# A change to a kernel

A Trainium2 kernel in Tile. Each change is traced through the code before it is run; then its result is given, and at the end why.

## The inputs

The reference program's inputs, by name, type and shape:

~~~text
x: float32 [128, 64, 128]
ctx_1024: float32 [128, 64, 128]
mask_Bx1x1xS2_if1: int32 [128, 1, 1, 64]
g_xattn: float32 [2]
g_ffn: float32 [2]
L0_xattn_Wq: float32 [128, 128]
L0_xattn_bq: float32 [128]
L0_xattn_Wk: float32 [128, 128]
L0_xattn_bk: float32 [128]
L0_xattn_Wv: float32 [128, 128]
L0_xattn_bv: float32 [128]
L0_xattn_Wo: float32 [128, 128]
L0_xattn_bo: float32 [128]
L0_ffn_router_w: float32 [8, 128]
L0_ffn_W1: float32 [8, 128, 512]
L0_ffn_b1: float32 [8, 512]
L0_ffn_W2: float32 [8, 512, 128]
L0_ffn_b2: float32 [8, 128]
L1_xattn_Wv: float32 [8, 8]
L1_xattn_Wk: float32 [8, 8]
L1_xattn_Wq: float32 [8, 8]
L1_xattn_Wo: float32 [128, 128]
L1_xattn_bo: float32 [128]
L1_ffn_gate_w: float32 [128, 4]
L1_ffn_gate_b: float32 [4]
L1_ffn_dp_w1: float32 [128, 64]
L1_ffn_dp_b1: float32 [64]
L1_ffn_dp_w2: float32 [64, 1]
L1_ffn_dp_b2: float32 [1]
L1_ffn_ew1: float32 [4, 128, 256]
L1_ffn_eb1: float32 [4, 256]
L1_ffn_ew2: float32 [4, 256, 128]
L1_ffn_eb2: float32 [4, 128]
~~~

## The kernel

This version passes the check below.

~~~python
from contextlib import ExitStack
import concourse.bass as bass
import concourse.tile as tile
from concourse import mybir
from concourse.masks import make_identity
from concourse._compat import with_exitstack
F32 = mybir.dt.float32
I32 = mybir.dt.int32
AF = mybir.ActivationFunctionType
ALU = mybir.AluOpType
AX = mybir.AxisListType
PSUM = bass.MemoryType.PSUM
P = 128
S = 64
H = 16
HD = 8
G = 512
NT = G // P
E0, F0 = 8, 512
E1, F1 = 4, 256
EPS = 1e-5
NEG = -1e20
@with_exitstack
def tile_gated_cross_attention(ctx: ExitStack, tc: tile.TileContext, a: dict, out: bass.AP):
    nc = tc.nc
    x_d = a["x"].rearrange("b s d -> (b s) d")
    c_d = a["ctx_1024"].rearrange("b s d -> (b s) d")
    m_d = a["mask_Bx1x1xS2_if1"].rearrange("b o q s -> b (o q s)")
    o_d = out.rearrange("b s d -> (b s) d")
    n_groups = x_d.shape[0] // G
    const = ctx.enter_context(tc.tile_pool(name="const", bufs=1))
    io = ctx.enter_context(tc.tile_pool(name="io", bufs=3))
    grp = ctx.enter_context(tc.tile_pool(name="grp", bufs=2))
    att = ctx.enter_context(tc.tile_pool(name="att", bufs=3))
    sml = ctx.enter_context(tc.tile_pool(name="sml", bufs=3))
    ps_s = ctx.enter_context(tc.tile_pool(name="ps_s", bufs=2, space=PSUM))
    ps_t = ctx.enter_context(tc.tile_pool(name="ps_t", bufs=1, space=PSUM))
    ps_av = ctx.enter_context(tc.tile_pool(name="ps_av", bufs=2, space=PSUM))
    ps_mm = ctx.enter_context(tc.tile_pool(name="ps_mm", bufs=2, space=PSUM))
    ps_y = ctx.enter_context(tc.tile_pool(name="ps_y", bufs=1, space=PSUM))
    def mm_tile(name):
        return ps_mm.tile([P, G], F32, tag="mm", name=name)
    def load_group(g):
        rows = bass.ts(g, G)
        xt = io.tile([P, NT, P], F32, tag="x", name=f"x_{g}")
        nc.sync.dma_start(out=xt, in_=x_d[rows, :].rearrange("(t p) d -> p t d", p=P))
        ct = io.tile([P, NT, P], F32, tag="c", name=f"c_{g}")
        nc.sync.dma_start(out=ct, in_=c_d[rows, :].rearrange("(t p) d -> p t d", p=P))
        mi = io.tile([P, NT, S], I32, tag="mi", name=f"mi_{g}")
        for j in range(2):
            src = m_d[2 * NT * g : 2 * NT * (g + 1), :].rearrange("(t j) k -> j t k", j=2)[j]
            nc.sync.dma_start(out=mi[S * j : S * (j + 1)], in_=src.partition_broadcast(S))
        return xt, ct, mi
    ident = const.tile([P, P], F32, name="ident")
    make_identity(nc, ident)
    ahead = {0: load_group(0)}
    def column(name, n=P):
        t = const.tile([P, 1], F32, name=f"col_{name}")
        if n < P:
            nc.gpsimd.memset(t, 0.0)
        nc.sync.dma_start(out=t[:n], in_=a[name].rearrange("(p o) -> p o", o=1))
        return t
    def row(name, n=P):
        t = const.tile([P, n], F32, name=f"row_{name}")
        nc.sync.dma_start(out=t, in_=a[name].partition_broadcast(P))
        return t
    def square(name):
        t = const.tile([P, P], F32, name=f"w_{name}")
        nc.sync.dma_start(out=t, in_=a[name])
        return t
    def transposed(src, n, name):
        pt = mm_tile(f"pt_{name}")
        nc.tensor.transpose(pt[:, :n], src, ident[:n, :n])
        t = const.tile([P, n], F32, name=f"tr_{name}")
        nc.vector.tensor_copy(t, pt[:, :n])
        return t
    wq0, wk0, wv0, wo0 = (square(f"L0_xattn_{w}") for w in ("Wq", "Wk", "Wv", "Wo"))
    bq0, bk0 = column("L0_xattn_bq"), column("L0_xattn_bk")
    bv0, bo0 = row("L0_xattn_bv"), row("L0_xattn_bo")
    bo1 = row("L1_xattn_bo")
    gates = const.tile([P, 4], F32, name="gates")
    nc.sync.dma_start(out=gates[:, 0:2], in_=a["g_xattn"].partition_broadcast(P))
    nc.sync.dma_start(out=gates[:, 2:4], in_=a["g_ffn"].partition_broadcast(P))
    tg = const.tile([P, 4], F32, name="tg")
    nc.scalar.activation(tg, gates, AF.Tanh)
    tg_att = (tg[:, 0:1], tg[:, 1:2])
    tg_ffn = (tg[:, 2:3], tg[:, 3:4])
    w1 = const.tile([P, E0, F0], F32, name="w1")
    w2 = const.tile([P, E0, F0 // P, P], F32, name="w2")
    for e in range(E0):
        nc.gpsimd.dma_start(out=w1[:, e, :], in_=a["L0_ffn_W1"][e])
        nc.gpsimd.dma_start(out=w2[:, e], in_=a["L0_ffn_W2"][e].rearrange("(c f) d -> f c d", f=P))
    ew1 = const.tile([P, E1, F1], F32, name="ew1")
    nc.gpsimd.dma_start(out=ew1, in_=a["L1_ffn_ew1"].rearrange("e d f -> d e f"))
    ew2 = const.tile([P, E1, F1 // P, P], F32, name="ew2")
    nc.gpsimd.dma_start(out=ew2, in_=a["L1_ffn_ew2"].rearrange("e (c f) d -> f e c d", f=P))
    own = const.tile([P, H], F32, name="own")
    nc.vector.tensor_reduce(own, ident.rearrange("p (h d) -> p h d", d=HD), AX.X, ALU.add)
    own4 = const.tile([P, 4], F32, name="own4")
    nc.vector.tensor_reduce(own4, own.rearrange("p (q r) -> p r q", r=4), AX.X, ALU.add)
    bk4 = const.tile([P, 4], F32, name="bk4")
    nc.vector.tensor_scalar(bk4, own4, bk0, None, ALU.mult)
    nc.vector.tensor_scalar(bo0, bo0, tg_att[0], None, ALU.mult)
    nc.vector.tensor_scalar(bo1, bo1, tg_att[1], None, ALU.mult)
    mhalf = const.tile([P, NT], F32, name="mhalf")
    nc.gpsimd.memset(mhalf, -0.5)
    before = const.tile([P, E0, E0], F32, name="before")
    nc.gpsimd.memset(before, 0.0)
    for e in range(1, E0):
        nc.gpsimd.memset(before[:, e, 0:e], 1.0)
    rep = const.tile([HD, H, HD], F32, name="rep")
    nc.vector.tensor_copy(rep, ident[0:HD, 0:HD].unsqueeze(1).to_broadcast([HD, H, HD]))
    def block_diagonal(name):
        wt = const.tile([HD, HD], F32, name=f"wt_{name}")
        nc.sync.dma_start(out=wt, in_=a[name].rearrange("e d -> d e"))
        pr = mm_tile(f"pr_{name}")
        nc.tensor.matmul(pr[:, :HD], rep.rearrange("p h d -> p (h d)"), wt, start=True, stop=True)
        pc = const.tile([P, HD], F32, name=f"pc_{name}")
        nc.vector.tensor_copy(pc, pr[:, :HD])
        t = const.tile([P, H, HD], F32, name=f"bd_{name}")
        nc.vector.tensor_tensor(
            t, pc.unsqueeze(1).to_broadcast([P, H, HD]), own.unsqueeze(2).to_broadcast([P, H, HD]), ALU.mult
        )
        return t.rearrange("p h d -> p (h d)")
    wq1, wk1, wv1 = (block_diagonal(f"L1_xattn_{w}") for w in ("Wq", "Wk", "Wv"))
    wo1 = transposed(square("L1_xattn_Wo"), P, "wo1")
    def even_odd(src, name):
        t = const.tile([P, 2, S], F32, name=f"eo_{name}")
        nc.vector.tensor_copy(
            t.rearrange("p j (a d) -> p a j d", d=HD), src.rearrange("p (a j d) -> p a j d", j=2, d=HD)
        )
        return t
    wv0, wv1, bv0 = even_odd(wv0, "wv0"), even_odd(wv1, "wv1"), even_odd(bv0, "bv0")
    def rows_of(name, n, src):
        t = const.tile([n, src.shape[-1]], F32, name=f"rows_{name}")
        nc.sync.dma_start(out=t, in_=src)
        return t
    rw = transposed(rows_of("rw", E0, a["L0_ffn_router_w"]), E0, "rw")
    b1c = transposed(rows_of("b1", E0 * F0 // P, a["L0_ffn_b1"].rearrange("e (c f) -> (e c) f", f=P)), E0 * F0 // P, "b1")
    b2r = rows_of("b2", E0, a["L0_ffn_b2"])
    eb1c = transposed(rows_of("eb1", E1 * F1 // P, a["L1_ffn_eb1"].rearrange("e (c f) -> (e c) f", f=P)), E1 * F1 // P, "eb1")
    eb2r = rows_of("eb2", E1, a["L1_ffn_eb2"])
    gw = const.tile([P, E1], F32, name="gw")
    nc.sync.dma_start(out=gw, in_=a["L1_ffn_gate_w"])
    gb = row("L1_ffn_gate_b", E1)
    dpb2 = row("L1_ffn_dp_b2", 1)
    dpw1 = const.tile([P, P], F32, name="dpw1")
    nc.gpsimd.memset(dpw1, 0.0)
    nc.sync.dma_start(out=dpw1[:, 0 : P // 2], in_=a["L1_ffn_dp_w1"])
    dpb1 = column("L1_ffn_dp_b1", P // 2)
    dpw2 = const.tile([P, 1], F32, name="dpw2")
    nc.gpsimd.memset(dpw2, 0.0)
    nc.sync.dma_start(out=dpw2[0 : P // 2], in_=a["L1_ffn_dp_w2"])
    VW = 2 * (HD + 1)
    vblks = []
    for i in range(4):
        v = const.tile([P, 4, H // 2, VW], F32, name=f"vblk{i}")
        nc.gpsimd.memset(v, 0.0)
        for j in range(2):
            c = j * (HD + 1) + HD
            nc.gpsimd.memset(v[S * j : S * (j + 1), :, :, c : c + 1], 1.0)
        vblks.append(v)
    count = [0]
    def turned(src, name, pool, tag):
        pt = mm_tile(f"pt_{name}")
        for t in range(NT):
            nc.tensor.transpose(pt[:, bass.ts(t, P)], src[:, t, :], ident)
        r = pool.tile([P, G], F32, tag=tag, name=name)
        nc.scalar.copy(r, pt)
        return r
    def normed(xt, name):
        st = sml.tile([P, NT, 6], F32, tag="st", name=f"st_{name}")
        mv = sml.tile([P, NT, 2], F32, tag="mv", name=f"mv_{name}")
        for t in range(NT):
            nc.vector.bn_stats(st[:, t, :], xt[:, t, :])
        for t in range(NT):
            nc.vector.bn_aggr(mv[:, t, :], st[:, t, :])
        var = sml.tile([P, NT], F32, tag="var", name=f"var_{name}")
        nc.vector.tensor_scalar(var, mv[:, :, 1], EPS, None, ALU.add)
        rstd = sml.tile([P, NT], F32, tag="rstd", name=f"rstd_{name}")
        nc.gpsimd.tensor_tensor(rstd, var, mhalf, ALU.pow)
        xn = grp.tile([P, NT, P], F32, tag="xn", name=f"xn_{name}")
        for t in range(NT):
            nc.vector.tensor_scalar(
                xn[:, t, :], xt[:, t, :], mv[:, t, 0:1], rstd[:, t : t + 1], ALU.subtract, ALU.mult
            )
        return turned(xn, f"xnT_{name}", grp, "xnT")
    def attention(l, g, xt, cT, neg):
        name = f"{l}_{g}"
        wq, wk, wv, wo = ((wq0, wk0, wv0, wo0), (wq1, wk1, wv1, wo1))[l]
        scale = float(1.0 / (HD if l == 0 else P) ** 0.5)
        xT = normed(xt, f"a{name}")
        xb = grp.tile([P, NT, P], F32, tag="xb", name=f"xb_{name}")
        nc.gpsimd.tensor_tensor(
            xb, xt, (bo0, bo1)[l].unsqueeze(1).to_broadcast([P, NT, P]), ALU.add
        )
        pq = mm_tile(f"pq_{name}")
        nc.tensor.matmul(pq, wq, xT, start=True, stop=True)
        qT = grp.tile([P, G], F32, tag="qT", name=f"qT_{name}")
        if l == 0:
            nc.vector.tensor_scalar(qT, pq, bq0, None, ALU.add)
        else:
            nc.vector.tensor_copy(qT, pq)
        pk = mm_tile(f"pk_{name}")
        nc.tensor.matmul(pk, wk, cT, start=True, stop=True)
        kb = grp.tile([P, G // S, 4, S], F32, tag="kb", name=f"kb_{name}")
        pk3 = pk.rearrange("p (b k) -> p b k", k=S)
        for r in range(4):
            if r % 2:
                nc.scalar.activation(
                    kb[:, :, r, :], pk3, AF.Identity,
                    bias=bk4[:, r : r + 1] if l == 0 else 0.0, scale=own4[:, r : r + 1],
                )
            elif l == 0:
                nc.vector.tensor_scalar(kb[:, :, r, :], pk3, bk0, own4[:, r : r + 1], ALU.add, ALU.mult)
            else:
                nc.vector.tensor_scalar(kb[:, :, r, :], pk3, own4[:, r : r + 1], None, ALU.mult)
        x1 = grp.tile([P, NT, P], F32, tag=f"xa{l}", name=f"xa_{name}")
        for u in range(2):
            un = f"{name}_{u}"
            pv = mm_tile(f"pv_{un}")
            vb = vblks[count[0] % len(vblks)]
            count[0] += 1
            for j in range(2):
                half = slice(S * j, S * (j + 1))
                for b in range(4):
                    nc.tensor.matmul(
                        pv[half, bass.ts(b, S)], cT[:, bass.ts(4 * u + b, S)], wv[:, j, :], start=True, stop=True
                    )
                got = pv[half, : 4 * S].rearrange("p (b a d) -> p b a d", b=4, d=HD)
                dst = vb[half, :, :, j * (HD + 1) : j * (HD + 1) + HD]
                if l == 0:
                    nc.vector.tensor_tensor(
                        dst, got,
                        bv0[half, j, :].rearrange("p (a d) -> p a d", d=HD).unsqueeze(1)
                        .to_broadcast([S, 4, H // 2, HD]), ALU.add,
                    )
                else:
                    nc.vector.tensor_copy(dst, got)
            av = [ps_av.tile([P, H // 2, 2 * VW], F32, tag="av", name=f"av_{un}_{p}") for p in range(2)]
            for q in range(4):
                rows = slice(32 * q, 32 * (q + 1))
                sc = ps_s.tile([P, 2, 4, S], F32, tag="sc", name=f"sc_{un}_{q}")
                for p in range(2):
                    for j in range(2):
                        b = 4 * u + 2 * p + j
                        nc.tensor.matmul(
                            sc[S * j : S * (j + 1), p].rearrange("p h k -> p (h k)"),
                            qT[rows, bass.ts(b, S)],
                            kb[rows, b].rearrange("p h k -> p (h k)"),
                            start=True, stop=True,
                        )
                src = sc
                if l == 1:
                    src = att.tile([P, 2, 4, S], F32, tag="scm", name=f"scm_{un}_{q}")
                    nc.vector.tensor_tensor(
                        src, sc, neg[:, 2 * u : 2 * u + 2, :].unsqueeze(2).to_broadcast([P, 2, 4, S]), ALU.add
                    )
                src = src.rearrange("p c h k -> p (c h) k")
                mx = sml.tile([P, 8], F32, tag="mx", name=f"mx_{un}_{q}")
                nc.vector.tensor_reduce(mx, src, AX.X, ALU.max)
                sd = att.tile([P, 8, S], F32, tag="sd", name=f"sd_{un}_{q}")
                nc.vector.tensor_tensor(sd, src, mx.unsqueeze(2).to_broadcast([P, 8, S]), ALU.subtract)
                pt = ps_t.tile([P, 2, 2, P], F32, tag="pt", name=f"ptr_{un}_{q}")
                for c in range(4):
                    nc.tensor.transpose(
                        pt[:, c // 2, c % 2, :], sd[:, 2 * c : 2 * c + 2, :].rearrange("p h k -> p (h k)"), ident
                    )
                ex = att.tile([P, 2, 2, P], F32, tag="ex", name=f"ex_{un}_{q}")
                nc.scalar.activation(ex, pt, AF.Exp, scale=scale)
                for p in range(2):
                    for c in range(2):
                        nc.tensor.matmul(
                            av[p][:, 2 * q + c, :].rearrange("p (j n) -> p j n", j=2),
                            ex[:, p, c, :],
                            vb[:, 2 * p : 2 * p + 2, 2 * q + c, :],
                            start=True, stop=True,
                        )
            ot = att.tile([P, 2, P], F32, tag="ot", name=f"ot_{un}")
            rec = sml.tile([P, 2, H // 2, 2], F32, tag="rec", name=f"rec_{un}")
            for p in range(2):
                for j in range(2):
                    half = slice(S * j, S * (j + 1))
                    mine = av[p][half, :, VW * j : VW * (j + 1)].rearrange("p a (h n) -> p a h n", h=2)
                    nc.vector.reciprocal(rec[half, p], mine[:, :, :, HD])
                    nc.vector.tensor_tensor(
                        ot[half, p].rearrange("p (a h d) -> p a h d", h=2, d=HD),
                        mine[:, :, :, 0:HD],
                        rec[half, p].unsqueeze(3).to_broadcast([S, H // 2, 2, HD]), ALU.mult,
                    )
            po = mm_tile(f"po_{un}")
            for p in range(2):
                nc.tensor.transpose(po[:, bass.ts(p, P)], ot[:, p, :], ident)
            oT = att.tile([P, 2 * P], F32, tag="oT", name=f"oT_{un}")
            nc.scalar.copy(oT, po[:, : 2 * P])
            pw = mm_tile(f"pw_{un}")
            for p in range(2):
                nc.tensor.matmul(pw[:, bass.ts(p, P)], oT[:, bass.ts(p, P)], wo, start=True, stop=True)
            nc.vector.scalar_tensor_tensor(
                x1[:, 2 * u : 2 * u + 2, :].rearrange("p t d -> p (t d)"), pw[:, : 2 * P], tg_att[l],
                xb[:, 2 * u : 2 * u + 2, :].rearrange("p t d -> p (t d)"), ALU.mult, ALU.add,
            )
        return x1
    def ranks(lg, n, name):
        shape = [P, NT, n, n]
        of, other = lg.unsqueeze(3).to_broadcast(shape), lg.unsqueeze(2).to_broadcast(shape)
        gt = sml.tile(shape, F32, tag="gt", name=f"gt_{name}")
        nc.vector.tensor_tensor(gt, other, of, ALU.is_gt)
        eq = sml.tile(shape, F32, tag="eq", name=f"eq_{name}")
        nc.vector.tensor_tensor(eq, other, of, ALU.is_equal)
        for t in range(NT):
            nc.gpsimd.tensor_tensor(eq[:, t], eq[:, t], before[:, 0:n, 0:n], ALU.mult)
        nc.gpsimd.tensor_tensor(gt, gt, eq, ALU.add)
        rk = sml.tile([P, NT, n], F32, tag="rk", name=f"rk_{name}")
        nc.vector.tensor_reduce(rk, gt, AX.X, ALU.add)
        return rk
    def exponentials(lg, n, name):
        top = sml.tile([P, NT], F32, tag="top", name=f"top_{name}")
        nc.vector.tensor_reduce(top, lg, AX.X, ALU.max)
        ex = sml.tile([P, NT, n], F32, tag="gex", name=f"gex_{name}")
        nc.vector.tensor_tensor(ex, lg, top.unsqueeze(2).to_broadcast([P, NT, n]), ALU.subtract)
        nc.scalar.activation(ex, ex, AF.Exp)
        return ex
    def shares(ex, n, name, eps=0.0):
        z = sml.tile([P, NT], F32, tag="z", name=f"z_{name}")
        nc.vector.tensor_reduce(z, ex, AX.X, ALU.add)
        if eps:
            nc.vector.tensor_scalar(z, z, eps, None, ALU.add)
        nc.vector.reciprocal(z, z)
        nc.vector.tensor_tensor(ex, ex, z.unsqueeze(2).to_broadcast([P, NT, n]), ALU.mult)
    def router0(xT, name):
        pl = mm_tile(f"pl_{name}")
        for t in range(NT):
            nc.tensor.matmul(pl[:, bass.ts(t, E0)], xT[:, bass.ts(t, P)], rw, start=True, stop=True)
        lg = sml.tile([P, NT, E0], F32, tag="lg", name=f"lg_{name}")
        nc.vector.tensor_copy(lg.rearrange("p t e -> p (t e)"), pl[:, : NT * E0])
        w = exponentials(lg, E0, name)
        shares(w, E0, f"{name}_all")
        rk = ranks(lg, E0, name)
        nc.vector.scalar_tensor_tensor(w, rk, 2.0, w, ALU.is_lt, ALU.mult)
        shares(w, E0, f"{name}_top", 1e-8)
        return w
    def router1(xT, name):
        ph = mm_tile(f"pd_{name}")
        nc.tensor.matmul(ph, dpw1, xT, start=True, stop=True)
        hd = grp.tile([P, G], F32, tag="hd", name=f"hd_{name}")
        nc.vector.tensor_scalar(hd, ph, dpb1, 0.0, ALU.add, ALU.max)
        pl = mm_tile(f"pl_{name}")
        for t in range(NT):
            nc.tensor.matmul(pl[:, bass.ts(t, E1)], xT[:, bass.ts(t, P)], gw, start=True, stop=True)
        for t in range(NT):
            c = NT * E1 + t
            nc.tensor.matmul(pl[:, c : c + 1], hd[:, bass.ts(t, P)], dpw2, start=True, stop=True)
        lg = sml.tile([P, NT, E1], F32, tag="lg", name=f"lg_{name}")
        nc.vector.tensor_tensor(
            lg, pl[:, : NT * E1].rearrange("p (t e) -> p t e", e=E1),
            gb.unsqueeze(1).to_broadcast([P, NT, E1]), ALU.add,
        )
        z = sml.tile([P, NT], F32, tag="dz", name=f"dz_{name}")
        nc.vector.tensor_scalar(z, pl[:, NT * E1 : NT * E1 + NT], dpb2, None, ALU.add)
        na = sml.tile([P, NT], F32, tag="na", name=f"na_{name}")
        nc.vector.tensor_scalar(na, z, -1.0, None, ALU.mult)
        nc.vector.tensor_tensor(na, na, z, ALU.min)
        w = exponentials(lg, E1, name)
        nc.scalar.activation(na, na, AF.Exp)
        nc.scalar.activation(na, na, AF.Ln, bias=1.0)
        k = sml.tile([P, NT], F32, tag="k", name=f"k_{name}")
        nc.vector.scalar_tensor_tensor(k, z, 0.0, na, ALU.max, ALU.add)
        nc.vector.tensor_scalar(k, k, 0.5, 1.0 / 1.5, ALU.subtract, ALU.mult)
        nc.vector.tensor_scalar(k, k, 0.0, 1.0, ALU.max, ALU.min)
        nc.vector.tensor_scalar(k, k, 3.0, 1.0, ALU.mult, ALU.add)
        ge = sml.tile([P, NT], F32, tag="ge", name=f"ge_{name}")
        nc.vector.tensor_scalar(ge, k, 1.5, None, ALU.is_ge)
        nc.vector.scalar_tensor_tensor(ge, k, 2.5, ge, ALU.is_gt, ALU.add)
        nc.vector.scalar_tensor_tensor(ge, k, 3.5, ge, ALU.is_ge, ALU.add)
        rk = ranks(lg, E1, name)
        nc.vector.tensor_tensor(rk, rk, ge.unsqueeze(2).to_broadcast([P, NT, E1]), ALU.is_le)
        nc.vector.tensor_tensor(w, w, rk, ALU.mult)
        shares(w, E1, name)
        return w
    def experts(l, g, x1, wa, wb, ba, bb, n, f, func, router):
        name = f"f{l}_{g}"
        nf = f // P
        xT = normed(x1, name)
        w = router(xT, name)
        nc.vector.tensor_scalar(w, w, tg_ffn[l], None, ALU.mult)
        pwt = mm_tile(f"pwt_{name}")
        for t in range(NT):
            nc.tensor.transpose(pwt[:n, bass.ts(t, P)], w[:, t, :], ident)
        wT = grp.tile([n, G], F32, tag=f"wT{l}", name=f"wT_{name}")
        nc.vector.tensor_copy(wT, pwt[:n, :])
        pb = mm_tile(f"pb_{name}")
        for t in range(NT):
            nc.tensor.matmul(pb[:, bass.ts(t, P)], wT[:, bass.ts(t, P)], bb, start=True, stop=True)
        xf = x1.rearrange("p t d -> p (t d)")
        nc.vector.tensor_tensor(xf, pb, xf, ALU.add)
        for e in range(n):
            hT = grp.tile([P, nf, G], F32, tag=f"hT{l}", name=f"hT_{name}_{e}")
            for c in range(nf):
                ph = mm_tile(f"ph_{name}_{e}_{c}")
                nc.tensor.matmul(ph, wa[:, e, bass.ts(c, P)], xT, start=True, stop=True)
                i = e * nf + c
                nc.scalar.activation(hT[:, c, :], ph, func, bias=ba[:, i : i + 1])
            y = ps_y.tile([P, NT, P], F32, tag="y", name=f"y_{name}_{e}")
            for t in range(NT):
                for c in range(nf):
                    nc.tensor.matmul(
                        y[:, t, :], hT[:, c, bass.ts(t, P)], wb[:, e, c, :], start=(c == 0), stop=(c == nf - 1)
                    )
            for t in range(NT):
                nc.vector.scalar_tensor_tensor(
                    x1[:, t, :], y[:, t, :], w[:, t, e : e + 1], x1[:, t, :], ALU.mult, ALU.add
                )
        return x1
    for g in range(n_groups):
        xt, ct, mi = ahead.pop(g)
        if g + 1 < n_groups:
            ahead[g + 1] = load_group(g + 1)
        neg = grp.tile([P, NT, S], F32, tag="neg", name=f"neg_{g}")
        nc.vector.tensor_scalar(neg, mi, 0, NEG, ALU.is_equal, ALU.mult)
        cT = turned(ct, f"cT_{g}", grp, "cT")
        xt = attention(0, g, xt, cT, neg)
        xt = experts(0, g, xt, w1, w2, b1c, b2r, E0, F0, AF.Gelu_apprx_tanh, router0)
        xt = attention(1, g, xt, cT, neg)
        xt = experts(1, g, xt, ew1, ew2, eb1c, eb2r, E1, F1, AF.Relu, router1)
        nc.sync.dma_start(out=o_d[bass.ts(g, G), :].rearrange("(t p) d -> p t d", p=P), in_=xt)
_INS = [
    "x", "ctx_1024", "mask_Bx1x1xS2_if1", "g_xattn", "g_ffn",
    "L0_xattn_Wq", "L0_xattn_bq", "L0_xattn_Wk", "L0_xattn_bk", "L0_xattn_Wv", "L0_xattn_bv",
    "L0_xattn_Wo", "L0_xattn_bo",
    "L0_ffn_router_w", "L0_ffn_W1", "L0_ffn_b1", "L0_ffn_W2", "L0_ffn_b2",
    "L1_xattn_Wv", "L1_xattn_Wk", "L1_xattn_Wq", "L1_xattn_Wo", "L1_xattn_bo",
    "L1_ffn_gate_w", "L1_ffn_gate_b", "L1_ffn_dp_w1", "L1_ffn_dp_b1", "L1_ffn_dp_w2", "L1_ffn_dp_b2",
    "L1_ffn_ew1", "L1_ffn_eb1", "L1_ffn_ew2", "L1_ffn_eb2",
]
def kernel(**inputs):
    import numpy as np
    import concourse.bacc as bacc
    from concourse.bass_utils import run_bass_kernel_spmd
    nc = bacc.Bacc("TRN2", target_bir_lowering=False, num_devices=1)
    arrays, args = {}, {}
    for name in _INS:
        arr = np.ascontiguousarray(inputs[name])
        arrays[f"in_{name}"] = arr
        args[name] = nc.dram_tensor(f"in_{name}", arr.shape, mybir.dt.from_np(arr.dtype), kind="ExternalInput").ap()
    out = nc.dram_tensor("out_0", arrays["in_x"].shape, F32, kind="ExternalOutput").ap()
    with tile.TileContext(nc) as tc:
        tile_gated_cross_attention(tc, args, out)
    r = run_bass_kernel_spmd(nc, [arrays], core_ids=[0])
    return r.results[0]["out_0"]
~~~

## The check

Each version is built for the chip and then run in the instruction-level simulator with its race detector on. The run must end, and the outputs must be finite and agree with the reference within bounds. A version can fail by a data race, a semaphore race, a deadlock, NaN or inf, wrong values, a read of memory that it has not written, or a refusal by the build. The simulator fills memory that was never written with NaN and refuses most reads of bytes that still belong to an earlier tile. Tile gives a tile its slot at its first write; tiles of one tag take their slots in the order in which the code first writes them, while other ready work may be reordered; a deadlock over slots is found when the kernel is built. The race detector takes semaphore waits and drains, with what follows from them, as order. Queue order serves between TensorE's matmuls and transposes, except in the row-tile case below; on another engine it does not order a compute instruction's write after an earlier compute instruction's read, whatever the distance. It also counts as data races, when nothing orders them, two engines on one PSUM bank and 32-partition quadrant, reads included; two matmuls from different row tiles of one tiling mode into one bank and quadrant; and two Pool instructions in which different Q7 cores both read or both write the same 16 partitions, the cores being counted from each operand's start partition. A wait on an engine's compute instruction covers its earlier compute instructions. Most reads of SBUF or PSUM bytes last written under another tensor's name are refused, padding included.

## Change 1, to the kernel above

~~~diff
--- before.py
+++ after.py
@@ -29,10 +29,10 @@
     o_d = out.rearrange("b s d -> (b s) d")
     n_groups = x_d.shape[0] // G
     const = ctx.enter_context(tc.tile_pool(name="const", bufs=1))
-    io = ctx.enter_context(tc.tile_pool(name="io", bufs=3))
+    io = ctx.enter_context(tc.tile_pool(name="io", bufs=2))
     grp = ctx.enter_context(tc.tile_pool(name="grp", bufs=2))
     att = ctx.enter_context(tc.tile_pool(name="att", bufs=3))
-    sml = ctx.enter_context(tc.tile_pool(name="sml", bufs=3))
+    sml = ctx.enter_context(tc.tile_pool(name="sml", bufs=2))
     ps_s = ctx.enter_context(tc.tile_pool(name="ps_s", bufs=2, space=PSUM))
     ps_t = ctx.enter_context(tc.tile_pool(name="ps_t", bufs=1, space=PSUM))
     ps_av = ctx.enter_context(tc.tile_pool(name="ps_av", bufs=2, space=PSUM))
@@ -161,11 +161,11 @@
             nc.gpsimd.memset(v[S * j : S * (j + 1), :, :, c : c + 1], 1.0)
         vblks.append(v)
     count = [0]
-    def turned(src, name, pool, tag):
+    def turned(src, name, pool, tag, bufs=None):
         pt = mm_tile(f"pt_{name}")
         for t in range(NT):
             nc.tensor.transpose(pt[:, bass.ts(t, P)], src[:, t, :], ident)
-        r = pool.tile([P, G], F32, tag=tag, name=name)
+        r = pool.tile([P, G], F32, tag=tag, name=name, bufs=bufs)
         nc.scalar.copy(r, pt)
         return r
     def normed(xt, name):
@@ -179,14 +179,16 @@
         nc.vector.tensor_scalar(var, mv[:, :, 1], EPS, None, ALU.add)
         rstd = sml.tile([P, NT], F32, tag="rstd", name=f"rstd_{name}")
         nc.gpsimd.tensor_tensor(rstd, var, mhalf, ALU.pow)
-        xn = grp.tile([P, NT, P], F32, tag="xn", name=f"xn_{name}")
+        xn = grp.tile([P, NT, P], F32, tag=f"xn{name[0]}", name=f"xn_{name}")
         for t in range(NT):
             nc.vector.tensor_scalar(
                 xn[:, t, :], xt[:, t, :], mv[:, t, 0:1], rstd[:, t : t + 1], ALU.subtract, ALU.mult
             )
-        return turned(xn, f"xnT_{name}", grp, "xnT")
-    def attention(l, g, xt, cT, neg):
+        return turned(xn, f"xnT_{name}", grp, f"xnT{name[0]}")
+    def attention(l, g, state):
         name = f"{l}_{g}"
+        assert state["done"] == 2 * l
+        xt, cT, neg = state["x"], state["cT"], state["neg"]
         wq, wk, wv, wo = ((wq0, wk0, wv0, wo0), (wq1, wk1, wv1, wo1))[l]
         scale = float(1.0 / (HD if l == 0 else P) ** 0.5)
         xT = normed(xt, f"a{name}")
@@ -215,7 +217,8 @@
                 nc.vector.tensor_scalar(kb[:, :, r, :], pk3, bk0, own4[:, r : r + 1], ALU.add, ALU.mult)
             else:
                 nc.vector.tensor_scalar(kb[:, :, r, :], pk3, own4[:, r : r + 1], None, ALU.mult)
-        x1 = grp.tile([P, NT, P], F32, tag=f"xa{l}", name=f"xa_{name}")
+        x1 = grp.tile([P, NT, P], F32, tag=f"xa{l}", name=f"xa_{name}", bufs=3)
+        yield
         for u in range(2):
             un = f"{name}_{u}"
             pv = mm_tile(f"pv_{un}")
@@ -237,6 +240,7 @@
                     )
                 else:
                     nc.vector.tensor_copy(dst, got)
+            yield
             av = [ps_av.tile([P, H // 2, 2 * VW], F32, tag="av", name=f"av_{un}_{p}") for p in range(2)]
             for q in range(4):
                 rows = slice(32 * q, 32 * (q + 1))
@@ -250,6 +254,7 @@
                             kb[rows, b].rearrange("p h k -> p (h k)"),
                             start=True, stop=True,
                         )
+                yield
                 src = sc
                 if l == 1:
                     src = att.tile([P, 2, 4, S], F32, tag="scm", name=f"scm_{un}_{q}")
@@ -261,6 +266,7 @@
                 nc.vector.tensor_reduce(mx, src, AX.X, ALU.max)
                 sd = att.tile([P, 8, S], F32, tag="sd", name=f"sd_{un}_{q}")
                 nc.vector.tensor_tensor(sd, src, mx.unsqueeze(2).to_broadcast([P, 8, S]), ALU.subtract)
+                yield
                 pt = ps_t.tile([P, 2, 2, P], F32, tag="pt", name=f"ptr_{un}_{q}")
                 for c in range(4):
                     nc.tensor.transpose(
@@ -268,6 +274,7 @@
                     )
                 ex = att.tile([P, 2, 2, P], F32, tag="ex", name=f"ex_{un}_{q}")
                 nc.scalar.activation(ex, pt, AF.Exp, scale=scale)
+                yield
                 for p in range(2):
                     for c in range(2):
                         nc.tensor.matmul(
@@ -288,6 +295,7 @@
                         mine[:, :, :, 0:HD],
                         rec[half, p].unsqueeze(3).to_broadcast([S, H // 2, 2, HD]), ALU.mult,
                     )
+            yield
             po = mm_tile(f"po_{un}")
             for p in range(2):
                 nc.tensor.transpose(po[:, bass.ts(p, P)], ot[:, p, :], ident)
@@ -300,7 +308,8 @@
                 x1[:, 2 * u : 2 * u + 2, :].rearrange("p t d -> p (t d)"), pw[:, : 2 * P], tg_att[l],
                 xb[:, 2 * u : 2 * u + 2, :].rearrange("p t d -> p (t d)"), ALU.mult, ALU.add,
             )
-        return x1
+            yield
+        state["x"], state["done"] = x1, 2 * l + 1
     def ranks(lg, n, name):
         shape = [P, NT, n, n]
         of, other = lg.unsqueeze(3).to_broadcast(shape), lg.unsqueeze(2).to_broadcast(shape)
@@ -378,11 +387,15 @@
         nc.vector.tensor_tensor(w, w, rk, ALU.mult)
         shares(w, E1, name)
         return w
-    def experts(l, g, x1, wa, wb, ba, bb, n, f, func, router):
+    def experts(l, g, state, wa, wb, ba, bb, n, f, func, router):
+        assert state["done"] == 2 * l + 1
+        x1 = state["x"]
         name = f"f{l}_{g}"
         nf = f // P
         xT = normed(x1, name)
+        yield
         w = router(xT, name)
+        yield
         nc.vector.tensor_scalar(w, w, tg_ffn[l], None, ALU.mult)
         pwt = mm_tile(f"pwt_{name}")
         for t in range(NT):
@@ -392,6 +405,7 @@
         pb = mm_tile(f"pb_{name}")
         for t in range(NT):
             nc.tensor.matmul(pb[:, bass.ts(t, P)], wT[:, bass.ts(t, P)], bb, start=True, stop=True)
+        yield
         xf = x1.rearrange("p t d -> p (t d)")
         nc.vector.tensor_tensor(xf, pb, xf, ALU.add)
         for e in range(n):
@@ -401,29 +415,60 @@
                 nc.tensor.matmul(ph, wa[:, e, bass.ts(c, P)], xT, start=True, stop=True)
                 i = e * nf + c
                 nc.scalar.activation(hT[:, c, :], ph, func, bias=ba[:, i : i + 1])
+                yield
             y = ps_y.tile([P, NT, P], F32, tag="y", name=f"y_{name}_{e}")
             for t in range(NT):
                 for c in range(nf):
                     nc.tensor.matmul(
                         y[:, t, :], hT[:, c, bass.ts(t, P)], wb[:, e, c, :], start=(c == 0), stop=(c == nf - 1)
                     )
+                yield
             for t in range(NT):
                 nc.vector.scalar_tensor_tensor(
                     x1[:, t, :], y[:, t, :], w[:, t, e : e + 1], x1[:, t, :], ALU.mult, ALU.add
                 )
-        return x1
-    for g in range(n_groups):
+        state["done"] = 2 * l + 2
+        if l == 1:
+            nc.sync.dma_start(out=o_d[bass.ts(g, G), :].rearrange("(t p) d -> p t d", p=P), in_=x1)
+    states = {}
+    def first_attention(g):
+        if g >= n_groups:
+            return
         xt, ct, mi = ahead.pop(g)
         if g + 1 < n_groups:
             ahead[g + 1] = load_group(g + 1)
-        neg = grp.tile([P, NT, S], F32, tag="neg", name=f"neg_{g}")
+        neg = grp.tile([P, NT, S], F32, tag="neg", name=f"neg_{g}", bufs=4)
         nc.vector.tensor_scalar(neg, mi, 0, NEG, ALU.is_equal, ALU.mult)
-        cT = turned(ct, f"cT_{g}", grp, "cT")
-        xt = attention(0, g, xt, cT, neg)
-        xt = experts(0, g, xt, w1, w2, b1c, b2r, E0, F0, AF.Gelu_apprx_tanh, router0)
-        xt = attention(1, g, xt, cT, neg)
-        xt = experts(1, g, xt, ew1, ew2, eb1c, eb2r, E1, F1, AF.Relu, router1)
-        nc.sync.dma_start(out=o_d[bass.ts(g, G), :].rearrange("(t p) d -> p t d", p=P), in_=xt)
+        states[g] = {"done": 0, "x": xt, "neg": neg, "cT": turned(ct, f"cT_{g}", grp, "cT", 4)}
+        yield from attention(0, g, states[g])
+    def second_attention(g):
+        if g in states:
+            yield from attention(1, g, states[g])
+    def first_experts(g):
+        if g < n_groups:
+            yield from experts(0, g, states[g], w1, w2, b1c, b2r, E0, F0, AF.Gelu_apprx_tanh, router0)
+    def second_experts(g):
+        if g in states:
+            yield from experts(1, g, states[g], ew1, ew2, eb1c, eb2r, E1, F1, AF.Relu, router1)
+    def both(*parts):
+        for part in parts:
+            yield from part
+    def beside(one, other, n_one, n_other):
+        done = [0, 0]
+        left = [one, other]
+        while any(left):
+            k = 0 if left[0] and (not left[1] or done[0] * n_other <= done[1] * n_one) else 1
+            done[k] += 1
+            if next(left[k], left) is left:
+                left[k] = None
+    beside(first_attention(0), iter(()), 1, 1)
+    for i in range(n_groups):
+        beside(
+            both(second_attention(i - 1), first_attention(i + 1)),
+            both(first_experts(i), second_experts(i - 1)),
+            2 * (1 + 2 * 15), (3 + 8 * 8) + (3 + 4 * 6),
+        )
+    beside(both(second_attention(n_groups - 1), second_experts(n_groups - 1)), iter(()), 1, 1)
 _INS = [
     "x", "ctx_1024", "mask_Bx1x1xS2_if1", "g_xattn", "g_ffn",
     "L0_xattn_Wq", "L0_xattn_bq", "L0_xattn_Wk", "L0_xattn_bk", "L0_xattn_Wv", "L0_xattn_bv",
~~~

### Trace

1. The diff in order, without judgement.
- Pools: `io` and `sml` go from bufs 3 to 2.
- `turned` gains `bufs`, passed to `pool.tile`.
- `normed`: tags `xn`/`xnT` split by `name[0]` ("a" or "f").
- `attention`: becomes a generator over `state`, with an assert on `done`. `xa{l}` gets bufs 3. Yields come after setup, after `vb`, three per `q`, after `ot`, and after `x1`.
- `experts`: becomes a generator. Yields come after `normed`, after the router, after `pb`, per `ph`, and per `t` of `y`. The output DMA moves inside.
- Driver: `neg` and `cT` get bufs 4. `both` and `beside` interleave the parts.

2. Yield counts. Attention: 1 + 2*(1 + 4*3 + 1 + 1) = 31, so two give 62. In experts the `yield` after the `y` matmuls stands inside `for t`, so each expert has nf + 4. Layer 0 has 3 + 8*8 = 67 and layer 1 has 3 + 4*6 = 27, total 94. Both constants match.

3. Can an assert fire? In the first call, `beside(first_attention(0), iter(()), 1, 1)`, the empty side ends at its first turn and the attention runs out, so states[0] has done=1.
- Trip i=0: `second_attention(-1)` and `second_experts(-1)` find no state. `first_experts(0)` sees 1 and leaves 2, while `first_attention(1)` leaves 1.
- Middle trip: `second_attention(i-1)` sees 2. Its `done = 3` is set in step 32 of the first side. `second_experts(i-1)` starts in step 68 of the other side. The test `done[0]*94 <= done[1]*62` puts done[0] at about 45 by then, past 32.
- Last trip i=n-1: `first_attention(n)` returns at once. The first side has only 31 steps, and after done[1]=67 it has been called 32 times or more, so it is exhausted with done=3.
- The final call runs attention, then experts, in sequence.
No assert fires.

4. Do tiles outlive their slots?
- `xa0_g` is written in trip g-1, updated in g, and read by `attention(1, g)` in g+1. Trip i holds i-1, i and i+1: three, against bufs 3. The first write of `xa0_{i+1}` needs `xa0_{i-2}` released, whose last reader was in trip i-1.
- `neg_g` and `cT_g` have the same span, against bufs 4.
- `xa1_g` lives only in trip g+1.
- `io`: `load_group(g+1)` is called in `first_attention(g)`. It reuses the slots of g-1, whose `x`, `c` and `mi` readers all stand in `first_attention(g-1)`. Two suffice.

5. `sml` at bufs 2. The router's `w` (tag `gex`) lives through a whole `experts`, but two `experts` follow one another through `both`, so the tile two back is finished. `st`, `mv`, `var` and `rstd` serve both streams, but `normed` contains no yield. `z` is taken twice in `router0`, each finished in place. `mx` and `rec` belong to the attention stream alone.

6. The other tiles held over yields. `xT` in `experts` is `xnTf`; attention now uses `xnTa`, so the interleaved `normed` calls cannot take its slot. `xb`, `qT`, `kb`, `sc`, `sd`, `ex`, `ot` and `av` are attention only, and at most one attention is open. `hT`, `wT` and `y` are experts only. The `vblks` are fixed tiles used in rotation; Tile orders their rewrites after the earlier `av` matmuls.

7. PSUM tag `mm`, two slots, both streams. Which `mm` tile is held over a yield? `pv` is copied before its yield; `po`, `pw`, `ph`, `pl` and `pwt` are read in their own step. Only `pb` is held: written, then `yield`, then `nc.vector.tensor_tensor(xf, pb, xf, ALU.add)`. In `experts(0)` it is written at done=(2,3): 2*94=188 > 3*62=186, so the experts side goes next and nothing intervenes. In `experts(1)` of a middle trip it is written at done[1]=70: 46*94=4324 <= 4340, so attention step 47 intervenes. This is step 16 of `first_attention(i+1)`, which writes `po` and `pw`.

8. Does that close a cycle? `pb` takes slot A and `po` slot B; `pw` needs a free one: B, once `oT` is copied from `po`, or A, released by an add that stands later in the code. That add needs only `pb` and the earlier accesses of `x1`, and it writes no new tile. First writes within one tag are held to code order, while other ready work may be reordered, so the ready add can be scheduled before `pw`. Then A frees too, and `pw` and later `mm` tiles find a slot. A wait for A would point forward in the code but would not return to itself.

9. Other cross waits: `ph` needs `hT`, `hT` needs the `y` matmuls of two experts back, and those need `y` released by earlier `x1` updates. All of them are earlier in the code, so no loop closes.

10. SBUF per partition, bytes.
- const: w1 and w2 32768, ew1 and ew2 8192, vblks 9216, the rest about 12864; about 63040.
- grp: xn 8192, xnT 8192, xb and qT 8192, kb 16384, xa 12288, hd 4096, wT 8192, hT 24576, neg 4096, cT 8192; 102400.
- att: 24576. io: 10240. sml: about 2976*2 = 5952.
The total is about 206208 against about 208 KiB. The margin is about 6.5 KiB, so it fits. PSUM is unchanged at 2+1+2+2+1 = 8 banks.

11. PSUM bits and collisions. `y` now spans yields, but each start/stop group over `c` is unbroken and the interleaved matmuls target other banks. The Trainium skill's PSUM page says `first_mm` clears only its own bank and quadrants. The `sc` row tiles for different `q` reach one bank only after the earlier slot was read, which follows its matmuls. No bank gains a new unordered pair.

12. Values. `experts` updates `x1` in place, and `state["x"]` still names it when `attention(1, g)` starts one trip later, after `beside` has drained both sides. The output DMA follows the last update of `x1` in code and reads `g` from its own generator. No arithmetic changed, and no operand moved to another engine.

13. Weighing. No assert, lifetime or space fault was found. The riskiest access is the first write of `pw` while `pb` is held across its yield; `nc.vector.tensor_tensor(xf, pb, xf, ALU.add)` closes it, as it waits on nothing later. A residual risk is a slot deadlock there, or the SBUF total if padding is larger than counted. The forecast is a pass.

Verdict before the run: it passes the check (chance of passing: 87 in 100).

### Result

The version passed the check.

## Why change 1 passed

A near version read memory that it had not written, or went out of bounds:

~~~text
RuntimeError: Attempt to read data for sbuf tensor xa_1_15_17094 (id: 2222) accessed memory that's potentially conflicting with
  - xa_1_12_14144 (line 219, id: 1853)
~~~

From that version to this one:

~~~diff
--- before.py
+++ after.py
@@ -188,4 +188,5 @@
     def attention(l, g, state):
         name = f"{l}_{g}"
+        assert state["done"] == 2 * l
         xt, cT, neg = state["x"], state["cT"], state["neg"]
         wq, wk, wv, wo = ((wq0, wk0, wv0, wo0), (wq1, wk1, wv1, wo1))[l]
@@ -218,5 +219,4 @@
                 nc.vector.tensor_scalar(kb[:, :, r, :], pk3, own4[:, r : r + 1], None, ALU.mult)
         x1 = grp.tile([P, NT, P], F32, tag=f"xa{l}", name=f"xa_{name}", bufs=3)
-        state["x"] = x1
         yield
         for u in range(2):
@@ -310,4 +310,5 @@
             )
             yield
+        state["x"], state["done"] = x1, 2 * l + 1
     def ranks(lg, n, name):
         shape = [P, NT, n, n]
@@ -388,4 +389,5 @@
         return w
     def experts(l, g, state, wa, wb, ba, bb, n, f, func, router):
+        assert state["done"] == 2 * l + 1
         x1 = state["x"]
         name = f"f{l}_{g}"
@@ -426,4 +428,5 @@
                     x1[:, t, :], y[:, t, :], w[:, t, e : e + 1], x1[:, t, :], ALU.mult, ALU.add
                 )
+        state["done"] = 2 * l + 2
         if l == 1:
             nc.sync.dma_start(out=o_d[bass.ts(g, G), :].rearrange("(t p) d -> p t d", p=P), in_=x1)
@@ -437,5 +440,5 @@
         neg = grp.tile([P, NT, S], F32, tag="neg", name=f"neg_{g}", bufs=4)
         nc.vector.tensor_scalar(neg, mi, 0, NEG, ALU.is_equal, ALU.mult)
-        states[g] = {"x": xt, "neg": neg, "cT": turned(ct, f"cT_{g}", grp, "cT", 4)}
+        states[g] = {"done": 0, "x": xt, "neg": neg, "cT": turned(ct, f"cT_{g}", grp, "cT", 4)}
         yield from attention(0, g, states[g])
     def second_attention(g):
@@ -460,5 +463,5 @@
                 left[k] = None
     beside(first_attention(0), iter(()), 1, 1)
-    for i in range(n_groups + 1):
+    for i in range(n_groups):
         beside(
             both(second_attention(i - 1), first_attention(i + 1)),
@@ -466,4 +469,5 @@
             2 * (1 + 2 * 15), (3 + 8 * 8) + (3 + 4 * 6),
         )
+    beside(both(second_attention(n_groups - 1), second_experts(n_groups - 1)), iter(()), 1, 1)
 _INS = [
     "x", "ctx_1024", "mask_Bx1x1xS2_if1", "g_xattn", "g_ffn",
~~~

The likeliest place to break was the drain, when no layer-0 work is left to hold layer-1 experts back. The near version looped over `range(n_groups + 1)`, and attention published `state["x"] = x1` before its first yield. In the extra trip `first_experts(n_groups)` is empty. After one attention step, 1*94 <= 0*62 is false, so `second_experts(n_groups - 1)` starts: it takes the new `x1`, and `normed` reads it before `scalar_tensor_tensor` has written it.

The message fits: a read for `xa_1_15` met bytes of `xa_1_12`, three groups back on a tag with bufs 3. The message does not print the reading line; `bn_stats` is likely.

The passing version ends with `both(second_attention(n_groups - 1), second_experts(n_groups - 1))` beside an empty iterator, so the order is sequential. It also sets `state["x"], state["done"]` only after the last write, and `assert state["done"] == 2 * l + 1` would stop an early start. In the full trips, experts(1) starts at other-side call 68, with 45 first-side calls made, past the 32nd that publishes.

The deciding rule, that most reads of bytes last written under another tensor's name are refused, comes from the check and the message; the order of calls comes from the code.

On a chip. No chip run of this version is shown, and a pass in the simulator leaves that open.

The trace in hindsight. Step 3 decided it: it ran both sides through the last trip and found that the final call runs "attention, then experts, in sequence".

Some slips concern the last group. Step 4's "`xa1_g` lives only in trip g+1" fails for g = n_groups-1: there is no such trip, and the tile lives in the final call. Step 12's "one trip later" has the same gap. None affects the forecast.

The yields 31, 67 and 27, the (46, 70) interleave at `pb`, and 206208 bytes with about 6,600 to spare all recount correctly. The pass settles both doubts of step 13: no slot deadlock and enough SBUF. Step 13 ranked `pb` riskiest, though the near version broke at the drain that step 3 had closed.

To carry over. When generator stages are interleaved by a step ratio, run the prologue and drain trips by hand with one side empty, and check that a tile handed over through shared state is published only after its last write by the producer.
